# A change to a kernel

A Trainium2 kernel in raw Bass. Each change is traced through the code before it is run; then its result is given, and at the end why.

## The inputs

From the reference program:

~~~python
kernel_name = 'mk_gnn_resnorm_d4_gnn_r8_680c00'
~~~

The reference program's inputs, by name, type and shape:

~~~text
x: float32 [12500, 32]
src: int32 [412500]
dst: int32 [412500]
edge_attr_16: float32 [412500, 16]
edge_attr_3: float32 [412500, 3]
edge_weight: float32 [412500]
L0_gnn_w1a: float32 [48, 96]
L0_gnn_b1a: float32 [96]
L0_gnn_w1b: float32 [96, 96]
L0_gnn_b1b: float32 [96]
L0_gnn_w2a: float32 [128, 48]
L0_gnn_b2a: float32 [48]
L0_gnn_w2b: float32 [48, 32]
L0_gnn_b2b: float32 [32]
L3_gnn_w1: float32 [1, 64]
L3_gnn_b1: float32 [64]
L3_gnn_w2: float32 [64, 384]
L3_gnn_b2: float32 [384]
~~~

## The kernel

This version passes the check below. Parts that the changes do not touch are left out, as marked.

~~~python
import math
import concourse.bass as bass
from concourse import mybir
from contextlib import ExitStack
F32 = mybir.dt.float32
BF16 = mybir.dt.bfloat16
FP8 = mybir.dt.float8e4
I32 = mybir.dt.int32
U8 = mybir.dt.uint8
ALU = mybir.AluOpType
ACT = mybir.ActivationFunctionType
AX = mybir.AxisListType
N, EDGES, D = 12500, 412500, 32
P = 128
NB = (N + P - 1) // P
NPAD = NB * P
LAST = N - (NB - 1) * P
EP = P
G = 10
GE = G * EP
E = -(-EDGES // (2 * GE)) * (2 * GE)
COLS = E // EP
NG = E // GE
PAIRS = NG // 2
DE, DI, DH = 16, 48, 96
HID = 64
STEPS, ALPHA = 10, 0.1
EPS = 1e-5
CB = 7
CW = CB * P
HW = CW // 2
NCH = NB // CB
HH = 14
HG = NB // HH
PLANE = NCH * HG * P * HH * CW
SPARE = -(-PLANE // (1 << 19)) << 19
DIGITS = 5
BATCH = 30
KPAD = EP * (COLS + 20)
NODE_BITS = 14
DST_MASK = (1 << NODE_BITS) - 1
DIV_CB = (9363, 16)
DIV_HH = (4682, 16)
TESTS = [48, 64, 128, 512, 2048, 8192, 32768, 131072]
NT = len(TESTS)
def view(ap, offset, dims):
    return bass.AP(ap.tensor, ap.offset + offset, [list(ap.ap[0])] + [list(d) for d in dims])
def plane_part(plane, u):
    parts = plane[0:PLANE, :].rearrange("(u p n) o -> u p (n o)", u=NCH * HG, p=P)
    return parts[bass.ds(u, 1), :, :].rearrange("a p n -> (a p) n")
def await_alone(eng, passed, sem, value):
    eng.wait_ge(sem, value)
    eng.sem_inc(passed, 1)
class Build:
    pass
def build(nc, io, out):
    ctx = ExitStack()
    with ctx:
        k = Build()
        k.io, k.out = io, out
        def sem(name):
            return ctx.enter_context(nc.semaphore(name))
        def sb(name, shape, dt, stack=ctx):
            return stack.enter_context(nc.sbuf_tensor(name, shape, dt))
        def pb(name, shape, dt, stack):
            return stack.enter_context(nc.psum_tensor(name, shape, dt))
        k.sem, k.sb, k.pb = sem, sb, pb
        def dram(name, shape, dt):
            return nc.dram_tensor(name, shape, dt, kind="Internal").ap()
# ... lines 70 to 77 left out
        k.passed_pool, k.passed_pe, k.passed_dve = sem("passed_pool"), sem("passed_pe"), sem("passed_dve")
        k.x = sb("x", [P, NB, D], F32)
        k.iota = sb("iota", [P, P], F32)
# ... lines 81 to 95 left out
def prepare(nc, k, s):
    sb, pb, sem, io = k.sb, k.pb, k.sem, k.io
    iota_i = sb("iota_i", [P, 2, P], I32, s)
    pcol = sb("pcol", [P, 1], F32, s)
    dst = sb("dst_i", [EP, COLS], I32, s)
# ... lines 101 to 107 left out
    mult = view(ta[:], 0, [[1, COLS]]).bitcast(F32)
# ... lines 109 to 113 left out
    GR = 3
    RP = NG // GR
# ... lines 116 to 120 left out
    xin = [sb(f"l0_xin{m}", [EP, G, DI], F32, s) for m in range(2)]
# ... lines 122 to 142 left out
    with nc.Block() as block:
        @block.sync
        def _(sp):
            sp.dma_start(dst[:], resident(io["dst"])).then_inc(edges_loaded, 16)
            sp.dma_start(src[:], resident(io["src"])).then_inc(edges_loaded, 16)
            sp.dma_start(dst_g[:], io["dst"].rearrange("(p g c) -> p g c", p=RP, g=GR)).then_inc(ranges_loaded, 16)
            sp.wait_ge(minus_ready, 1)
            for at in (0, KPAD + E):
# ... lines 151 to 175 left out
            with sp.Fori(1, bound + 1) as far:
                for n in range(2):
# ... lines 178 to 181 left out
                    sp.wait_ge(near_used, far * 2 + (NT - 2 + n))
                    sp.dma_start(near[n][:], resident(k.keys_d[bass.ds(at, E)])).then_inc(near_loaded[n], 16)
        @block.gpsimd
        def _(pool):
            pool.iota(iota_i[:, 0, :], [[1, P]], base=0, channel_multiplier=0).then_inc(iota_done, 1)
            pool.iota(iota_i[:, 1, 0:1], [[0, 1]], base=0, channel_multiplier=1).then_inc(iota_done, 1)
            def gather(i, m, first):
                n = i + 1
                await_alone(pool, k.passed_pool, idx_loaded[m], n * 16)
                if not first:
                    await_alone(pool, k.passed_pool, xin_stored[m], i * 16)
                for j in range(G):
                    pool.indirect_dma_start(xin[m][:, j, 0:D], None, io["x"],
                                            bass.IndirectOffsetOnAxis(idx[m][:, j:j + 1], 0)).then_inc(gathered[m], 16)
            for m in range(2):
                gather(0, m, True)
# ... lines 198 to 200 left out
            pool.wait_ge(dst_used, 1)
            pool.iota(number[:], [[1, COLS]], base=0, channel_multiplier=COLS).then_inc(iota_done, 1)
            with pool.Fori(PAIRS // 4, PAIRS) as i:
                for m in range(2):
                    gather(i, m, False)
        @block.scalar
        def _(act):
            def load(i, m):
                act.dma_start(idx[m][:], k.idx_view[bass.ds(i * 2 + m, 1), :, :].rearrange("a p j -> (a p) j")).then_inc(idx_loaded[m], 16)
                act.dma_start(view(ea[m][:], 0, [[1, G * DE]]), ea_view[bass.ds(i * 2 + m, 1), :, :].rearrange("a p j -> (a p) j")).then_inc(ea_loaded[m], 16)
            def group(i, m, first, last):
                if not (last and m == 1):
                    load(i + m, 1 - m)
                if not first:
                    act.wait_ge(xin_stored[m], i * 16)
                act.wait_ge(ea_loaded[m], (i + 1) * 16)
                nc.scalar.copy(xin[m][:, :, D:DI], ea[m][:]).then_inc(ea_copied, 1)
                act.wait_ge(gathered[m], (i + 1) * (16 * G))
                act.wait_ge(ea_copied, i * 2 + (m + 1))
                act.dma_start(k.xin_d[bass.ds(i * 2 + m, 1), :, :].rearrange("a p j -> (a p) j"),
                              view(xin[m][:], 0, [[1, G * DI]])).then_inc(xin_stored[m], 16)
            load(0, 0)
            for m in range(2):
# ... lines 224 to 238 left out
        def _(dve):
# ... lines 240 to 250 left out
            dve.drain()
            tt(key[:], tb[:], dst[:], ALU.bitwise_or).then_inc(key_ready, 1)
            nc.vector.tensor_copy(near[0][:].bitcast(F32), dst[:]).then_inc(packed_ready, 1)
            pair = view(near[1][:].bitcast(BF16), 0, [[2, COLS]])
            pair_hi = view(near[1][:].bitcast(BF16), 1, [[2, COLS]])
# ... lines 256 to 321 left out
            def over_partitions(n, count):
                dve.wait_ge(tests_turned, n)
                nc.vector.tensor_reduce(row[0:count, 16:17], tp[0:count, :], AX.X, ALU.max).then_inc(best_ready, 1)
                dve.wait_ge(best_turned, n)
# ... lines 326 to 368 left out
            for d in range(1, DIGITS):
                dve.drain()
                nc.vector.scalar_tensor_tensor(row[0:1, 0:1], tp[0:1, 0:1], float(16 ** d), row[0:1, 0:1], ALU.is_ge, ALU.add)
            dve.drain()
            nc.vector.tensor_copy(k.ctl[0:1, 1:2], row[0:1, 0:1])
# ... lines 374 to 377 left out
            def digit(d):
                ts(tb[:], key[:], 4 * d, 15, ALU.logical_shift_right, ALU.bitwise_and)
                dve.drain()
                nc.vector.tensor_copy(k.digit[:, d, :].bitcast(FP8), tb[:], saturate=False)
                dve.drain()
            digit(0)
            for d in range(1, DIGITS):
                with dve.If(planes > d):
                    digit(d)
        @block.tensor
        def _(pe):
            for n, count in ((1, NT + 1), (2, 1)):
                pe.wait_ge(tests_ready, n)
                nc.tensor.matmul(tp[0:count, :], tests[:, 0:count], k.ident[:], start=True, stop=True).then_inc(tests_turned, 1)
                pe.wait_ge(best_ready, n)
                nc.tensor.matmul(tp[0:1, 0:count], row[0:count, 16:17], k.ident[0:count, 0:count], start=True, stop=True).then_inc(best_turned, 1)
def fill_nodes(nc, dve, nodes, iota):
    nc.vector.tensor_copy(nodes[:, 0:P], iota[0:EP, :])
    done = P
    while done < NPAD:
        more = min(done, NPAD - done)
        dve.drain()
        nc.vector.tensor_scalar(nodes[:, done:done + more], nodes[:, 0:more], float(done), None, ALU.add)
        done += more
class Visits:
    def __init__(self, nc, k, s, psum, name, rows):
        self.nc, self.k, self.name, self.rows = nc, k, name, rows
        self.nodes = k.sb(f"{name}_nodes", [EP, NPAD], F32, s)
        self.onehot = k.sb(f"{name}_onehot", [EP, 2, G, P], F32, s)
        self.total = k.sb(f"{name}_total", [rows, NPAD + P], F32, s)
        self.ps = k.pb(f"{name}_visit_ps", [rows, 2, 512], F32, psum)
        self.onehot_ready = k.sem(f"{name}_onehot_ready")
        self.product_done = k.sem(f"{name}_product_done")
        self.added = k.sem(f"{name}_added")
        self.rows_free = k.sem(f"{name}_rows_free")
        self.zero = k.sb(f"{name}_zero", [1, P], F32, s)
        self.zero_ready = k.sem(f"{name}_zero_ready")
    def start_dve(self, dve):
        nc = self.nc
        nc.vector.memset(self.zero[:], 0.0).then_inc(self.zero_ready, 1)
        nc.vector.memset(self.total[:], 0.0)
        fill_nodes(nc, dve, self.nodes, self.k.iota)
        dve.drain().then_inc(self.added, 1)
        self.count = dve.alloc_register(f"{self.name}_visits_dve")
        self.before = dve.alloc_register(f"{self.name}_block_before")
        dve.reg_mov(self.count, 0)
        dve.reg_mov(self.before, NB)
    def start_pe(self, pe):
        pe.wait_ge(self.zero_ready, 1)
        self.nc.tensor.matmul(self.ps[:, 1, 0:P], self.zero[0:1, 0:self.rows], self.zero[0:1, :],
                              start=True, stop=True).then_inc(self.product_done, 1)
        self.count_pe = pe.alloc_register(f"{self.name}_visits_pe")
        pe.reg_mov(self.count_pe, 0)
    def blocks(self, eng, g):
        table = self.k.table
        first = eng.value_load(table[0:1, 0, bass.ds(g, 1)], min_val=0, max_val=NB - 1)
        end = eng.value_load(table[0:1, 1, bass.ds(g, 1)], min_val=1, max_val=NB)
        return first, end
    def add(self, dve, v):
        at = dve.snap(self.before, min_val=0, max_val=NB)
        dve.wait_ge(self.product_done, v + 1)
        dve.wait_ge(self.added, v + 1)
        part = self.total[:, bass.ds(at * P, P)]
        self.nc.vector.tensor_tensor(part, part, view(self.ps[:], ((v + 1) % 2) * 512, [[1, P]]), ALU.add).then_inc(self.added, 1)
    def group_dve(self, dve, g, dst):
        first, end = self.blocks(dve, g)
        with dve.Fori(first, end) as b:
            v = dve.snap(self.count, min_val=0, max_val=NG * NB)
            self.nc.vector.tensor_tensor(view(self.onehot[:], (v % 2) * (G * P), [[P, G], [1, P]]),
                                         view(dst, 0, [[1, G], [0, P]]),
                                         view(self.nodes[:], b * P, [[0, G], [1, P]]),
                                         ALU.is_equal).then_inc(self.onehot_ready, 1)
            self.add(dve, v)
            dve.reg_mov(self.before, b)
            dve.reg_add(self.count, self.count, 1)
    def finish_dve(self, dve):
        self.add(dve, dve.snap(self.count, min_val=0, max_val=NG * NB))
    def group_pe(self, pe, g, rows):
        first, end = self.blocks(pe, g)
        with pe.Fori(first, end):
            v = pe.snap(self.count_pe, min_val=0, max_val=NG * NB)
            pe.wait_ge(self.onehot_ready, v + 1)
            pe.wait_ge(self.added, v + 1)
            for j in range(G):
                mm = self.nc.tensor.matmul(view(self.ps[:], (v % 2) * 512, [[1, P]]), rows(j),
                                           view(self.onehot[:], (v % 2) * (G * P) + j * P, [[1, P]]),
                                           start=(j == 0), stop=(j == G - 1))
            mm.then_inc(self.product_done, 1)
            pe.reg_add(self.count_pe, self.count_pe, 1)
        pe.drain().then_inc(self.rows_free, 1)
def layer_norm(nc, dve, act, k, y, scratch, mean, var, sems, turn):
    squares_ready, root_ready = sems
    per_node = lambda a: view(a[:], 0, [[1, NB], [0, D]])
    if dve is not None:
        nc.vector.tensor_reduce(mean[:], y[:], AX.X, ALU.add)
        dve.drain()
        nc.vector.tensor_scalar(mean[:], mean[:], 1.0 / D, None, ALU.mult)
        dve.drain()
        nc.vector.tensor_tensor(y[:], y[:], per_node(mean), ALU.subtract)
        dve.drain()
        nc.vector.tensor_tensor(scratch[:], y[:], y[:], ALU.mult)
        dve.drain()
        nc.vector.tensor_reduce(var[:], scratch[:], AX.X, ALU.add)
        dve.drain()
        nc.vector.tensor_scalar(var[:], var[:], 1.0 / D, EPS, ALU.mult, ALU.add).then_inc(squares_ready, 1)
        dve.wait_ge(root_ready, turn)
        nc.vector.reciprocal(var[:], var[:])
        dve.drain()
        nc.vector.tensor_tensor(y[:], y[:], per_node(var), ALU.mult)
        dve.drain()
    else:
        act.wait_ge(squares_ready, turn)
        nc.scalar.sqrt(var[:], var[:]).then_inc(root_ready, 1)
def edge_network(nc, k, s):
    sb, pb, sem, io = k.sb, k.pb, k.sem, k.io
    M1 = DH + 1
    xin = [sb(f"e_xin{m}", [EP, G, DI], F32, s) for m in range(2)]
    dst = [sb(f"e_dst{m}", [EP, G], F32, s) for m in range(2)]
    split = [sb(f"e_split{m}", [EP, G, 2], BF16, s) for m in range(2)]
    hist_lo = sb("hist_lo", [EP, G, P], BF16, s)
    hist_hi = sb("hist_hi", [EP, G, NB], BF16, s)
    iota_h = sb("iota_h", [EP, P], BF16, s)
    xt = sb("xt", [DI + 1, 2, GE], F32, s)
    hid = [sb(f"e_hidden{m}", [EP, G, M1], F32, s) for m in range(2)]
    w1a = sb("w1a", [DI + 1, DH], F32, s)
    w1b = sb("w1b", [M1, M1], F32, s)
    count_row = sb("count_row", [M1, DH], F32, s)
    w2x = sb("w2x", [D, DI], F32, s)
    w2g = sb("w2g", [DH, DI], F32, s)
    b2a = sb("b2a", [DI, 1], F32, s)
    w2b = sb("w2b", [DI + 1, D], F32, s)
    stage_i = [sb(f"stage_i{m}", [EP, BATCH], I32, s) for m in range(2)]
    stage_v = [sb(f"stage_v{m}", [EP, BATCH], U8, s) for m in range(2)]
    weights_zero, weights_loaded = sem("e_weights_zero"), sem("e_weights_loaded")
    loaded = [sem(f"e_loaded{m}") for m in range(2)]
    group_read = sem("e_group_read")
    xt_ready, xt_evac, h_ready, h_evac = (sem("e_" + x) for x in ("xt_ready", "xt_evac", "h_ready", "h_evac"))
    hist_ready, hist_done = sem("hist_ready"), sem("hist_done")
    staged = [sem(f"staged{m}") for m in range(2)]
    stored = [sem(f"digits_stored{m}") for m in range(2)]
    cleared, clear_ready = sem("cleared"), sem("clear_ready")
    SUB = [(0, 4), (4, 4), (8, 2)]
    HT = 5
    zeros = sb("e_zeros", [P, CW], U8, s)
    RC = 135
    rel = sb("rel", [EP, RC, 3], F32, s)
    square = sb("rel_square", [EP, RC, 3], F32, s)
    norm = sb("rel_norm", [EP, RC], F32, s)
    unit = sb("rel_unit", [EP, RC, 5], F32, s)
    rel_loaded, unit_stored, unit_ready, norm_ready, root_ready = (sem(x) for x in (
        "rel_loaded", "unit_stored", "unit_ready", "norm_ready", "rel_root_ready"))
    with ExitStack() as q:
        vis = Visits(nc, k, s, q, "e", M1)
        xt_ps = pb("xt_ps", [DI, 3, 512], F32, q)
        h_ps = pb("h_ps", [EP, 2, 512], F32, q)
        last_ps = pb("e_last_ps", [P, 512], F32, q)
        hist_ps = last_ps[:, 0:NB]
        node_pe, node_act, node_dve = node_network(
            nc, k, vis, w1b, count_row, w2x, w2g, b2a, w2b, s,
            (xt_ps[0:D, 0:2, :], h_ps[0:M1, :, :], vis.ps[0:DH, :, :], last_ps[:, P:512]))
        with nc.Block() as block:
            @block.gpsimd
            def _(pool):
                planes = pool.value_load(k.ctl[0:1, 1:2], min_val=1, max_val=DIGITS)
                pool.wait_ge(clear_ready, 1)
                batches = COLS // BATCH
                def store_plane(d):
                    def batch(i, m, first):
                        if not first:
                            await_alone(pool, k.passed_pool, stored[m], pool.snap(issued[m], min_val=16 * BATCH, max_val=1 << 24))
                        at = (i * 2 + m) * BATCH
                        nc.gpsimd.tensor_copy(stage_i[m][:], k.index[:, bass.ds(at, BATCH)]).then_inc(staged[m], 1)
                        nc.gpsimd.tensor_copy(stage_v[m][:], k.digit[:, d, bass.ds(at, BATCH)]).then_inc(staged[m], 1)
                        pool.reg_add(turns[m], turns[m], 2)
                        await_alone(pool, k.passed_pool, staged[m], pool.snap(turns[m], min_val=2, max_val=1 << 24))
                        for j in range(BATCH):
                            pool.indirect_dma_start(k.planes[d], bass.IndirectOffsetOnAxis(stage_i[m][:, j:j + 1], 0),
                                                    stage_v[m][:, j:j + 1], None).then_inc(stored[m], 16)
                        pool.reg_add(issued[m], issued[m], 16 * BATCH)
# ... lines 557 to 566 left out
                for d in range(1, DIGITS):
                    with pool.If(planes > d):
                        with pool.Fori(0, NCH * HG * HH) as u:
                            part = k.planes[d][0:PLANE, :].rearrange("(u p n) o -> u p (n o)", p=P, n=CW)[bass.ds(u, 1), :, :]
                            pool.dma_start(part.rearrange("a p n -> (a p) n"), zeros[:]).then_inc(cleared, 16)
                        pool.wait_ge(cleared, NCH * HG * HH * 16 * d)
                        store_plane(d)
                for m in range(2):
                    await_alone(pool, k.passed_pool, stored[m], pool.snap(issued[m], min_val=16 * BATCH, max_val=1 << 24))
            @block.sync
            def _(sp):
# ... lines 578 to 585 left out
                def columns(a, c, width):
                    return a.rearrange("(p e) f -> p (e f)", p=EP)[:, bass.ds(c * (RC * width), RC * width)]
                sp.dma_start(view(rel[:], 0, [[1, RC * 3]]), columns(io["edge_attr_3"], 0, 3)).then_inc(rel_loaded, 16)
                with sp.Fori(1, COLS // RC) as c:
# ... lines 590 to 594 left out
                def load(i, m, first):
                    g = i * 2 + m
                    if not first:
                        sp.wait_ge(group_read, g - 1)
                        sp.wait_ge(xt_ready, g * 3 - 3)
                    def part(a):
                        return a[bass.ds(g, 1), :, :].rearrange("a p c -> (a p) c")
                    sp.dma_start(view(xin[m][:], 0, [[1, G * DI]]), part(k.xin_d)).then_inc(loaded[m], 16)
                    sp.dma_start(dst[m][:], part(k.dst_d.rearrange("(g p c) -> g p c", p=EP, c=G))).then_inc(loaded[m], 16)
                    sp.dma_start(view(split[m][:], 0, [[1, 2 * G]]),
                                 part(k.hist_d.rearrange("(g p c) t -> g p (c t)", p=EP, c=G))).then_inc(loaded[m], 16)
                for m in range(2):
                    load(0, m, True)
                with sp.Fori(1, PAIRS) as i:
                    for m in range(2):
                        load(i, m, False)
                sp.wait_ge(unit_stored, COLS // RC * 16)
            @block.tensor
            def _(pe):
                def group(i, m, first):
                    n = i * 2 + m
                    pe.wait_ge(loaded[m], (i + 1) * 48)
                    for b, (t0, tn) in enumerate(SUB):
                        if not first:
                            await_alone(pe, k.passed_pe, xt_evac, n * 3 + (b - 2))
                        for t in range(t0, t0 + tn):
                            mm = nc.tensor.transpose(xt_ps[:, b, (t - t0) * EP:(t - t0 + 1) * EP], xin[m][:, t, :],
                                                     k.ident[0:EP, 0:EP])
                        mm.then_inc(xt_ready, 1)
                    for b in range(2):
                        pe.wait_ge(xt_evac, n * 3 + (2 + b))
                        if not first:
                            pe.wait_ge(h_evac, n * 2 + (b - 1))
                        for t in range(HT):
                            mm = nc.tensor.matmul(h_ps[:, b, t * DH:(t + 1) * DH],
                                                  xt[:, m, (b * HT + t) * EP:(b * HT + t + 1) * EP], w1a[:],
                                                  start=True, stop=True)
                        mm.then_inc(h_ready, 1)
                    if not first:
                        pe.wait_ge(h_evac, n * 2)
                        vis.group_pe(pe, n - 1, lambda j: hid[1 - m][:, j, :])
                    pe.wait_ge(hist_ready, n + 1)
                    for j in range(G):
                        mm = nc.tensor.matmul(hist_ps, hist_lo[:, j, :], hist_hi[:, j, :], start=False,
                                              stop=False, skip_group_check=True)
                    mm.then_inc(hist_done, 1)
                pe.wait_ge(weights_loaded, 16 * 9)
                vis.start_pe(pe)
                nc.tensor.matmul(hist_ps, vis.zero[0:1, :], vis.zero[0:1, 0:NB], start=True, stop=False,
                                 skip_group_check=True)
                group(0, 0, True)
                group(0, 1, False)
                with pe.Fori(1, PAIRS) as i:
                    for m in range(2):
                        group(i, m, False)
                pe.wait_ge(h_evac, 2 * NG)
                vis.group_pe(pe, NG - 1, lambda j: hid[1][:, j, :])
                pe.wait_ge(xt_evac, 3 * NG)
                node_pe(pe)
            @block.scalar
            def _(act):
                with act.Fori(0, COLS // RC) as c:
                    act.wait_ge(norm_ready, c + 1)
                    nc.scalar.sqrt(norm[:], norm[:]).then_inc(root_ready, 1)
                act.wait_ge(weights_zero, 1)
                def group(i, m, first):
                    n = i * 2 + m
                    for b, (t0, tn) in enumerate(SUB):
                        act.wait_ge(xt_ready, n * 3 + (b + 1))
                        nc.scalar.copy(xt[0:DI, m, t0 * EP:(t0 + tn) * EP], xt_ps[:, b, 0:tn * EP]).then_inc(xt_evac, 1)
                    for b in range(2):
                        act.wait_ge(h_ready, n * 2 + (b + 1))
                        if not first and b == 0:
                            act.wait_ge(vis.rows_free, n - 1)
                        nc.scalar.activation(hid[m][:, b * HT:(b + 1) * HT, 0:DH],
                                             view(h_ps[:], b * 512, [[DH, HT], [1, DH]]), ACT.Relu).then_inc(h_evac, 1)
                for m in range(2):
                    group(0, m, True)
                with act.Fori(1, PAIRS) as i:
                    for m in range(2):
                        group(i, m, False)
                node_act(act)
            @block.vector
            def _(dve):
                tt = nc.vector.tensor_tensor
                nc.vector.memset(zeros[:].bitcast(I32), 0).then_inc(clear_ready, 1)
                for a in (w1b, count_row):
                    nc.vector.memset(a[:], 0.0)
                for a in (xt, w2b, *hid):
                    nc.vector.memset(a[:], 1.0)
                dve.drain()
                nc.vector.memset(w1b[DH:M1, DH:M1], 1.0)
                nc.vector.memset(count_row[DH:M1, :], 1.0)
                nc.vector.tensor_copy(iota_h[:], k.iota[0:EP, :])
                dve.drain().then_inc(weights_zero, 1)
                vis.start_dve(dve)
                def directions(c, first):
                    dve.wait_ge(rel_loaded, (c + 1) * 16)
                    tt(square[:], rel[:], rel[:], ALU.mult)
                    dve.drain()
                    nc.vector.tensor_reduce(norm[:], square[:], AX.X, ALU.add).then_inc(norm_ready, 1)
                    dve.wait_ge(root_ready, c + 1)
                    nc.vector.reciprocal(norm[:], norm[:])
                    dve.drain()
                    if not first:
                        dve.wait_ge(unit_stored, c * 16)
                    for to, frm, n in ((0, 1, 2), (2, 0, 1), (3, 1, 2)):
                        tt(unit[:, :, to:to + n], rel[:, :, frm:frm + n], view(norm[:], 0, [[1, RC], [0, n]]), ALU.mult)
                    dve.drain().then_inc(unit_ready, 1)
                directions(0, True)
                with dve.Fori(1, COLS // RC) as c:
                    directions(c, False)
                def group(i, m, first):
                    n = i * 2 + m
                    dve.wait_ge(loaded[m], (i + 1) * 48)
                    if not first:
                        dve.wait_ge(hist_done, n)
                    tt(hist_lo[:], view(split[m][:], 0, [[2, G], [0, P]]), view(iota_h[:], 0, [[0, G], [1, P]]), ALU.is_equal)
                    tt(hist_hi[:], view(split[m][:], 1, [[2, G], [0, NB]]), view(iota_h[:], 0, [[0, G], [1, NB]]),
                       ALU.is_equal).then_inc(hist_ready, 1)
                    vis.group_dve(dve, n, dst[m][:])
                    dve.drain().then_inc(group_read, 1)
                group(0, 0, True)
                group(0, 1, False)
                with dve.Fori(1, PAIRS) as i:
                    for m in range(2):
                        group(i, m, False)
                vis.finish_dve(dve)
                dve.wait_ge(hist_done, NG)
                nc.vector.tensor_copy(view(k.small[:], 1, [[2, NB]]), hist_ps)
                node_dve(dve)
STRIPS = P // D
HALVES = [(0, 4 * P), (4 * P, CW - 4 * P)]
def node_network(nc, k, vis, w1b, count_row, w2x, w2g, b2a, w2b, s, banks):
    sb, pb, sem = k.sb, k.pb, k.sem
    M1 = DH + 1
    stage = sb("x_stage", [P, CB, D], F32, s)
    x_t = sb("x_t", [D, CW], F32, s)
    agg = sb("agg_t", [M1, CW], F32, s)
    inv = sb("inv_count", [DH, CW], F32, s)
    h2 = sb("h2", [DI + 1, CW], F32, s)
    names = ("staged", "turned", "turned_copied", "sums", "sums_copied", "counts", "mean", "h2", "h2_copied", "out", "taken")
    (staged, turned, turned_copied, sums_ready, sums_copied, counts_ready, mean_ready, h2_ready, h2_copied,
# ... lines 738 to 740 left out
    def node_pe(pe):
        pe.wait_ge(sums_final, 1)
        def chunk(c, first):
            await_alone(pe, k.passed_pe, staged, c + 1)
            for j in range(CB):
                mm = nc.tensor.transpose(x_ps[:, j // 4, (j % 4) * P:(j % 4 + 1) * P], stage[:, j, :], k.ident[:])
            mm.then_inc(turned, 1)
            for b, (at, n) in enumerate(HALVES):
                mm = nc.tensor.matmul(a_ps[:, b, 0:n], w1b[:], vis.total[:, bass.ds(c * CW + at, n)], start=True, stop=True)
            mm.then_inc(sums_ready, 1)
            pe.wait_ge(sums_copied, c + 1)
            for b, (at, n) in enumerate(HALVES):
                mm = nc.tensor.matmul(c_ps[:, b, 0:n], count_row[:], agg[:, at:at + n], start=True, stop=True)
            mm.then_inc(counts_ready, 1)
            if not first:
                pe.wait_ge(taken, c)
            for j in range(CB):
                mm = nc.tensor.matmul(o_ps[:, CB * D + j:CB * D + j + 1], agg[:, j * P:(j + 1) * P],
                                      k.ident[0:M1, DH:M1], start=True, stop=True)
            mm.then_inc(counts_ready, 1)
            pe.wait_ge(mean_ready, c + 1)
            pe.wait_ge(turned_copied, c + 1)
            for b, (at, n) in enumerate(HALVES):
                nc.tensor.matmul(a_ps[0:DI, b, 0:n], w2g[:], agg[0:DH, at:at + n], start=True, stop=False)
                mm = nc.tensor.matmul(a_ps[0:DI, b, 0:n], w2x[:], x_t[:, at:at + n], start=False, stop=True)
            mm.then_inc(h2_ready, 1)
            pe.wait_ge(h2_copied, c + 1)
            for j in range(CB):
                mm = nc.tensor.matmul(o_ps[:, j * D:(j + 1) * D], h2[:, j * P:(j + 1) * P], w2b[:], start=True, stop=True)
            mm.then_inc(out_ready, 1)
        chunk(0, True)
        with pe.Fori(1, NCH) as c:
            chunk(c, False)
    def node_act(act):
        act.wait_ge(ones_ready, 1)
        def chunk(c, first):
            if not first:
                act.wait_ge(taken, c)
            nc.scalar.copy(stage[:], k.x[:, bass.ds(c * CB, CB), :]).then_inc(staged, 1)
            act.wait_ge(turned, c + 1)
            for b, (at, n) in enumerate(HALVES):
# ... lines 782 to 811 left out
def propagate(nc, k, s):
    sb, pb, sem = k.sb, k.pb, k.sem
# ... lines 814 to 831 left out
    with ExitStack() as q:
        prod = [pb(f"p_prod{m}", [P, 2, 512], F32, q) for m in range(2)]
        back = [pb(f"p_back{m}", [P, CB * D], F32, q) for m in range(2)]
        with nc.Block() as block:
            def each_chunk(eng, u, planes, body):
                with eng.Fori(0, planes) as d:
                    with eng.Fori(0, NCH // 2) as c2:
                        n = eng.snap(u, min_val=0, max_val=passes * DIGITS * NCH)
                        body(n, d, c2)
                        eng.reg_add(u, u, 1)
# ... lines 842 to 846 left out
                def load_plane(d):
                    with sp.Fori(0, NCH // 2) as c2:
                        n = sp.snap(u, min_val=0, max_val=passes * DIGITS * NCH)
                        for m in range(2):
                            for h in range(HG):
                                sp.wait_ge(a_used, n * (2 * HG) + (HG * m + h + 1))
                                sp.dma_start(view(slots[h][:], 0, [[1, HH * CW]]),
                                             plane_part(k.planes[d], c2 * (2 * HG) + (m * HG + h))).then_inc(a_loaded[h], 16)
                        sp.reg_add(u, u, 1)
# ... lines 856 to 864 left out
            def _(pe):
# ... lines 866 to 870 left out
                def product(n, m, source, p=None):
                    pe.wait_ge(product_copied, n * 2 + (m + 1))
                    for h in range(HG):
                        if p is not None:
                            await_alone(pe, k.passed_pe, parts_ready, p * HG + (h + 1))
                        await_alone(pe, k.passed_pe, a_loaded[h], n * 32 + 16 * (m + 1))
                        for j in range(HH):
                            for r in range(3):
                                for w in range(2):
# ... lines 880 to 882 left out
                                    mm = nc.tensor.matmul(prod[m][rows, w, 0:HW], source[:, h * HH + j, r * D:(r + 1) * D],
                                                          slots[h][:, j, w * HW:(w + 1) * HW].bitcast(FP8),
                                                          start=(unit < STRIPS), stop=(unit >= NB * 3 - STRIPS),
                                                          tile_position=(0, strip * D))
                        mm.then_inc(a_used, 1)
                    pe.drain().then_inc(product_ready, 1)
                def turn_back(n, d, m):
                    pe.wait_ge(product_copied, n * 2 + (m + 3))
                    pe.wait_ge(taken, n * 2 + (m + 1))
                    for j in range(CB):
                        mm = nc.tensor.matmul(back[m][:, j * D:(j + 1) * D], turned[:, m, j * P:(j + 1) * P],
                                              select[:, bass.ds(d * D, D)], start=True, stop=True)
                    mm.then_inc(summed, 1)
                def one_pass(p, source):
                    with pe.Fori(0, planes) as d:
# ... lines 898 to 923 left out
                def body(n, d, c2):
                    for m in range(2):
                        act.wait_ge(product_ready, n * 2 + (m + 1))
                        act.wait_ge(summed, n * 2 + (m + 1))
                        nc.scalar.copy(view(turned[:], m * CW, [[HW, 2], [1, HW]]),
                                       view(prod[m][:], 0, [[512, 2], [1, HW]])).then_inc(product_copied, 1)
# ... lines 930 to 935 left out
            def _(dve):
# ... lines 937 to 947 left out
                of_src = view(norms[:], 1, [[2, NB], [0, D]])
                def split(frm, to):
                    for r in range(3):
                        nc.vector.tensor_copy(to(r), frm)
                        if r < 2:
                            dve.drain()
                            tt(frm, frm, to(r), ALU.subtract)
                            dve.drain()
# ... lines 956 to 970 left out
                def new_f(c):
                    part = view(agg[:], c * (CB * D), [[1, CB * D]])
                    dve.drain()
                    tt(view(agg[:], c * (CB * D), [[D, CB], [1, D]]), view(agg[:], c * (CB * D), [[D, CB], [1, D]]),
                       view(norms[:], c * (2 * CB), [[2, CB], [0, D]]), ALU.mult)
                    dve.drain()
                    nc.vector.scalar_tensor_tensor(chunk_f[:], part, 1.0 - ALPHA, view(tenth[:], c * (CB * D), [[1, CB * D]]),
                                                   ALU.mult, ALU.add)
                    dve.drain()
                    nc.vector.tensor_copy(part, chunk_zero[:])
                def next_parts(to):
                    def finish(c):
                        new_f(c)
                        f = view(chunk_f[:], 0, [[D, CB], [1, D]])
                        tt(f, f, view(norms[:], c * (2 * CB) + 1, [[2, CB], [0, D]]), ALU.mult)
                        dve.drain()
                        split(f, lambda r: view(to[:], c * (CB * 3 * D) + r * D, [[3 * D, CB], [1, D]]))
                    return finish
                def into_x(c):
                    new_f(c)
                    part = view(k.x[:], c * (CB * D), [[1, CB * D]])
                    tt(part, part, chunk_f[:], ALU.add)
                def all_parts():
                    dve.drain()
                    split(agg[:], lambda r: parts[0][:, :, r * D:(r + 1) * D])
                    dve.drain()
                    nc.vector.memset(agg[:], 0.0)
# ... lines 998 to 1022 left out
def tensor_messages(nc, k, s):
    sb, pb, sem, io = k.sb, k.pb, k.sem, k.io
    U = 8
# ... lines 1026 to 1028 left out
    RD = 6 * U * U
# ... lines 1030 to 1036 left out
    dst = [sb(f"m_dst{m}", [EP, G], F32, s) for m in range(2)]
    kept = [sb(f"m_dst_kept{m}", [EP, G], F32, s) for m in range(2)]
    unit = [sb(f"m_unit{m}", [EP, G, 5], F32, s) for m in range(2)]
    FX = 8 * U
# ... lines 1041 to 1043 left out
    RW = 2 * U + 1
    FIRST, LONG = U * RW, 2 * U * RW
    PW = 5 * U * RW
    SUMMED = D * (U + 1)
# ... lines 1048 to 1050 left out
    nodes = sb("m_nodes", [EP, NPAD], F32, s)
    onehot = [sb(f"m_onehot{m}", [EP, G, P], F32, s) for m in range(3)]
# ... lines 1053 to 1069 left out
    RB = 2
    NBAT = G // RB
    BETWEEN = (1, 0, 0)
    onehot_ready, difference_ready = sem("m_onehot_ready"), sem("m_difference_ready")
    def blocks(eng, g):
        first = eng.value_load(k.table[0:1, 0, bass.ds(g, 1)], min_val=0, max_val=NB - 1)
        end = eng.value_load(k.table[0:1, 1, bass.ds(g, 1)], min_val=1, max_val=NB)
        return first, end
    with ExitStack() as q:
        r_ps = pb("radial_ps", [EP, 2, RB, 512], F32, q)
        v_ps = pb("m_visit_ps", [P, 3, 512], F32, q)
        with nc.Block() as block:
            @block.gpsimd
            def _(pool):
                def gather(i, m, first):
                    await_alone(pool, k.passed_pool, idx_loaded[m], (i + 1) * 16)
                    if not first:
                        await_alone(pool, k.passed_pool, copied, i * 2 + (m - 1))
                    for j in range(G):
                        pool.indirect_dma_start(src[m][:, j, :], None, k.x3_d,
                                                bass.IndirectOffsetOnAxis(idx[m][:, j:j + 1], 0)).then_inc(gathered[m], 16)
                def features(n, turn, m, first):
                    mul = lambda to, a, b: nc.gpsimd.tensor_tensor(to, a, b, ALU.mult).then_inc(pool_step, 1)
                    shifted = lambda at: view(cyclic[m][:], at, [[5 * U, G], [5, U], [1, 3]])
                    r_o = lambda at: view(unit[m][:], at, [[5, G], [0, U], [1, 3]])
                    await_alone(pool, k.passed_pool, loaded[m], turn * 48)
                    if not first:
                        await_alone(pool, k.passed_pool, features_ready, n)
                    await_alone(pool, k.passed_pool, copied, n + 1)
                    mul(pool_t[0][:], shifted(0), r_o(0))
                    mul(pool_t[1][:], shifted(2), r_o(1))
                    mul(pool_t[2][:], shifted(1), r_o(2))
                    part = lambda i: view(pool_t[0][:], i, [[3 * U, G], [3, U]])
                    s_out = view(feat[m][:], U, [[FX, G], [1, U]])
                    await_alone(pool, k.passed_pool, pool_step, n * 5 + 3)
                    nc.gpsimd.tensor_tensor(s_out, part(0), part(1), ALU.add).then_inc(pool_step, 1)
                    nc.gpsimd.tensor_tensor(view(feat[m][:], 3 * U, [[FX, G], [1, U], [2 * U, 3]]), pool_t[1][:], pool_t[2][:],
                                            ALU.subtract).then_inc(pool_step, 1)
                    await_alone(pool, k.passed_pool, pool_step, n * 5 + 5)
                    nc.gpsimd.tensor_tensor(s_out, s_out, part(2), ALU.add).then_inc(features_ready, 1)
                gather(0, 0, True)
# ... lines 1111 to 1119 left out
            def _(sp):
# ... lines 1121 to 1124 left out
                def load_indices(g, turn, m, first):
                    if not first:
                        sp.wait_ge(gathered[m], turn * (16 * G))
                    sp.dma_start(idx[m][:], k.idx_view[bass.ds(g, 1), :, :].rearrange("a p j -> (a p) j")).then_inc(idx_loaded[m], 16)
                def load(g, m, first):
                    if not first:
                        sp.wait_ge(hid_ready, g - 1)
                        sp.wait_ge(onehot_ready, g - 1)
                        sp.wait_ge(rows_ready, g - 1)
                    part = lambda a: a[bass.ds(g, 1), :, :].rearrange("a p c -> (a p) c")
                    sp.dma_start(edge_w[m][:], bass.AP(io["edge_weight"].tensor, g * GE, [[0, HID], [1, GE]])).then_inc(loaded[m], 16)
                    sp.dma_start(dst[m][:], part(k.dst_d.rearrange("(g p c) -> g p c", p=EP, c=G))).then_inc(loaded[m], 16)
                    sp.dma_start(view(unit[m][:], 0, [[1, 5 * G]]),
                                 part(k.dir_d.rearrange("(g p c) t -> g p (c t)", p=EP, c=G))).then_inc(loaded[m], 16)
# ... lines 1139 to 1157 left out
            def _(act):
                act.wait_ge(w_loaded, 64)
                act.wait_ge(w_ready, 2)
                def group(i, m, first):
# ... lines 1162 to 1173 left out
                    nc.scalar.copy(cyclic[m][:, :, :, 0:3], f1)
                    nc.scalar.copy(cyclic[m][:, :, :, 3:5], view(src[m][:], U, [[D, G], [3, U], [1, 2]])).then_inc(copied, 1)
                    block, _ = blocks(act, n)
                    if not first:
                        act.wait_ge(rows_free, n - 1)
                    if not (first and m == 0):
                        act.wait_ge(onehot_ready, n)
                    for j in range(G):
                        last = nc.scalar.activation(difference[:, j, :], nodes[:, bass.ds(block * P, P)], ACT.Abs,
                                                    bias=dst[m][:, j:j + 1], scale=-1.0)
                    last.then_inc(difference_ready, 1)
                    act.wait_ge(difference_ready, n + 1)
                    nc.scalar.activation(onehot[m][:], difference[:], ACT.Relu, bias=one[:, 0:1], scale=-1.0).then_inc(onehot_ready, 1)
                for m in range(2):
                    group(0, m, True)
# ... lines 1189 to 1193 left out
            def _(pe):
# ... lines 1195 to 1201 left out
                def radial(n, m, b, first):
                    half = (m * NBAT + b) % 2
                    if not (first and b < 2):
                        pe.wait_ge(r_used, n * NBAT + (b - 1))
                    for t in range(RB):
                        mm = nc.tensor.matmul(r_ps[:, half, t, 0:RD], hid[m][:, b * RB + t, :], w2[:], start=True, stop=True)
                    mm.then_inc(r_ready, 1)
                def product(v, one, m, tiles):
                    for j in tiles:
                        mm = nc.tensor.matmul(view(v_ps[:], (v % 3) * 512, [[U + 1, D], [1, U + 1]]), onehot[one][:, j, :],
                                              view(prod[m][:], j * PW + FIRST, [[RW, D], [1, U + 1]]),
                                              start=(j == 0), stop=(j == G - 1))
                    if G - 1 in tiles:
                        mm.then_inc(product_done, 1)
                        pe.reg_add(count, count, 1)
                def visit_number():
                    return pe.snap(count, min_val=0, max_val=NG * NB)
                def further_visits(n, m):
                    first, end = blocks(pe, n)
                    with pe.If(end - first > 1):
                        with pe.Fori(first + 1, end):
                            x = pe.snap(extras, min_val=0, max_val=NG * NB)
                            pe.wait_ge(extra_ready, x + 1)
                            pe.reg_add(extras, extras, 1)
                            v = visit_number()
                            await_alone(pe, k.passed_pe, added, v + 2)
                            product(v, 2, m, range(G))
                    pe.drain().then_inc(rows_free, 1)
                def group(n, m):
# ... lines 1231 to 1233 left out
                    for b in range(NBAT):
                        radial(n, m, b, False)
                        if b == 1:
                            pe.wait_ge(rows_ready, n)
                            pe.wait_ge(onehot_ready, n)
                            await_alone(pe, k.passed_pe, added, v + 2)
                        if b >= 1:
                            tiles = range(done, G if b == NBAT - 1 else done + BETWEEN[b - 1])
# ... lines 1242 to 1251 left out
                pe.wait_ge(rows_ready, NG)
                pe.wait_ge(onehot_ready, NG)
                v = visit_number()
                await_alone(pe, k.passed_pe, added, v + 2)
                product(v, 1, 1, range(G))
                further_visits(NG - 1, 1)
            @block.vector
            def _(dve):
# ... lines 1260 to 1288 left out
                def add(v, drained=False):
                    at = dve.snap(block_2, min_val=0, max_val=NB)
                    bank = ((v + 1) % 3) * 512
                    if not drained:
                        dve.drain()
                    await_alone(dve, k.passed_dve, product_done, v + 1)
                    red(visit[:], view(v_ps[:], bank, [[U + 1, D], [1, U + 1]]), AX.X, ALU.add)
                    dve.drain()
                    part = view(sums[:], at * D, [[1, D]])
                    tt(part, part, visit[:], ALU.add).then_inc(added, 1)
                    dve.reg_mov(block_2, block_1)
                def one_hot(to, m, b):
                    return tt(to[:], view(kept[m][:], 0, [[1, G], [0, P]]), view(nodes[:], b * P, [[0, G], [1, P]]), ALU.is_equal)
                def visits(m, drained=False):
# ... lines 1303 to 1306 left out
                    with dve.If(end - block > 1):
                        with dve.Fori(block + 1, end) as b:
                            v = dve.snap(count, min_val=0, max_val=NG * NB)
                            dve.wait_ge(product_done, dve.snap(extra_used, min_val=2, max_val=NG * NB))
                            one_hot(onehot[2], m, b).then_inc(extra_ready, 1)
                            add(v)
                            dve.reg_mov(block_1, b)
# ... lines 1314 to 1367 left out
_INPUTS = ["x", "src", "dst", "edge_attr_16", "edge_attr_3", "edge_weight",
           "L0_gnn_w1a", "L0_gnn_b1a", "L0_gnn_w1b", "L0_gnn_b1b", "L0_gnn_w2a", "L0_gnn_b2a", "L0_gnn_w2b", "L0_gnn_b2b",
           "L3_gnn_w1", "L3_gnn_b1", "L3_gnn_w2", "L3_gnn_b2"]
def kernel(**inputs):
# ... lines 1372 to 1381 left out
    for name in _INPUTS:
# ... lines 1383 to 1386 left out
        io[name] = nc.dram_tensor(f"in_{name}", a.shape, mybir.dt.from_np(a.dtype), kind="ExternalInput").ap()
    out = nc.dram_tensor("out_x", (N, D), F32, kind="ExternalOutput").ap()
# ... lines 1389 to 1392 left out
~~~

## The check

Each version is built for the chip and then run in the instruction-level simulator with its race detector on. The run must end, and the outputs must be finite and agree with the reference within bounds. A version can fail by a data race, a semaphore race, a deadlock, NaN or inf, wrong values, a read of memory that it has not written, or a refusal by the build. The simulator fills memory that was never written with NaN and refuses most reads of bytes that still belong to an earlier tile. The race detector takes semaphore waits and drains, with what follows from them, as order. Queue order serves between TensorE's matmuls and transposes, except in the row-tile case below; on another engine it does not order a compute instruction's write after an earlier compute instruction's read, whatever the distance. It also counts as data races, when nothing orders them, two engines on one PSUM bank and 32-partition quadrant, reads included; two matmuls from different row tiles of one tiling mode into one bank and quadrant; and two Pool instructions in which different Q7 cores both read or both write the same 16 partitions, the cores being counted from each operand's start partition. A wait on an engine's compute instruction covers its earlier compute instructions. Most reads of SBUF or PSUM bytes last written under another tensor's name are refused, padding included.

## Change 1, to the kernel above

~~~diff
--- before.py
+++ after.py
@@ -402,7 +402,7 @@
 class Visits:
     def __init__(self, nc, k, s, psum, name, rows):
         self.nc, self.k, self.name, self.rows = nc, k, name, rows
-        self.nodes = k.sb(f"{name}_nodes", [EP, NPAD], F32, s)
+        self.bases = k.sb(f"{name}_bases", [EP, NB], F32, s)
         self.onehot = k.sb(f"{name}_onehot", [EP, 2, G, P], F32, s)
         self.total = k.sb(f"{name}_total", [rows, NPAD + P], F32, s)
         self.ps = k.pb(f"{name}_visit_ps", [rows, 2, 512], F32, psum)
@@ -416,7 +416,8 @@
         nc = self.nc
         nc.vector.memset(self.zero[:], 0.0).then_inc(self.zero_ready, 1)
         nc.vector.memset(self.total[:], 0.0)
-        fill_nodes(nc, dve, self.nodes, self.k.iota)
+        nc.vector.tensor_scalar(self.bases[:], self.k.iota[0:EP, 0:NB], float(P), None, ALU.mult)
+        nc.vector.tensor_copy(self.iota_ps, self.k.iota[0:EP, :])
         dve.drain().then_inc(self.added, 1)
         self.count = dve.alloc_register(f"{self.name}_visits_dve")
         self.before = dve.alloc_register(f"{self.name}_block_before")
@@ -443,10 +444,11 @@
         first, end = self.blocks(dve, g)
         with dve.Fori(first, end) as b:
             v = dve.snap(self.count, min_val=0, max_val=NG * NB)
-            self.nc.vector.tensor_tensor(view(self.onehot[:], (v % 2) * (G * P), [[P, G], [1, P]]),
-                                         view(dst, 0, [[1, G], [0, P]]),
-                                         view(self.nodes[:], b * P, [[0, G], [1, P]]),
-                                         ALU.is_equal).then_inc(self.onehot_ready, 1)
+            self.nc.vector.scalar_tensor_tensor(view(self.onehot[:], (v % 2) * (G * P), [[P, G], [1, P]]),
+                                                view(dst, 0, [[1, G], [0, P]]),
+                                                self.bases[:, bass.ds(b, 1)],
+                                                view(self.iota_ps, 0, [[0, G], [1, P]]),
+                                                ALU.subtract, ALU.is_equal).then_inc(self.onehot_ready, 1)
             self.add(dve, v)
             dve.reg_mov(self.before, b)
             dve.reg_add(self.count, self.count, 1)
@@ -496,7 +498,6 @@
     split = [sb(f"e_split{m}", [EP, G, 2], BF16, s) for m in range(2)]
     hist_lo = sb("hist_lo", [EP, G, P], BF16, s)
     hist_hi = sb("hist_hi", [EP, G, NB], BF16, s)
-    iota_h = sb("iota_h", [EP, P], BF16, s)
     xt = sb("xt", [DI + 1, 2, GE], F32, s)
     hid = [sb(f"e_hidden{m}", [EP, G, M1], F32, s) for m in range(2)]
     w1a = sb("w1a", [DI + 1, DH], F32, s)
@@ -532,6 +533,7 @@
         h_ps = pb("h_ps", [EP, 2, 512], F32, q)
         last_ps = pb("e_last_ps", [P, 512], F32, q)
         hist_ps = last_ps[:, 0:NB]
+        vis.iota_ps = last_ps[:, 3 * P:4 * P]
         node_pe, node_act, node_dve = node_network(
             nc, k, vis, w1b, count_row, w2x, w2g, b2a, w2b, s,
             (xt_ps[0:D, 0:2, :], h_ps[0:M1, :, :], vis.ps[0:DH, :, :], last_ps[:, P:512]))
@@ -685,7 +687,6 @@
                 dve.drain()
                 nc.vector.memset(w1b[DH:M1, DH:M1], 1.0)
                 nc.vector.memset(count_row[DH:M1, :], 1.0)
-                nc.vector.tensor_copy(iota_h[:], k.iota[0:EP, :])
                 dve.drain().then_inc(weights_zero, 1)
                 vis.start_dve(dve)
                 def directions(c, first):
@@ -709,8 +710,8 @@
                     dve.wait_ge(loaded[m], (i + 1) * 48)
                     if not first:
                         dve.wait_ge(hist_done, n)
-                    tt(hist_lo[:], view(split[m][:], 0, [[2, G], [0, P]]), view(iota_h[:], 0, [[0, G], [1, P]]), ALU.is_equal)
-                    tt(hist_hi[:], view(split[m][:], 1, [[2, G], [0, NB]]), view(iota_h[:], 0, [[0, G], [1, NB]]),
+                    tt(hist_lo[:], view(split[m][:], 0, [[2, G], [0, P]]), view(vis.iota_ps, 0, [[0, G], [1, P]]), ALU.is_equal)
+                    tt(hist_hi[:], view(split[m][:], 1, [[2, G], [0, NB]]), view(vis.iota_ps, 0, [[0, G], [1, NB]]),
                        ALU.is_equal).then_inc(hist_ready, 1)
                     vis.group_dve(dve, n, dst[m][:])
                     dve.drain().then_inc(group_read, 1)
~~~

### Trace

1. The diff in order, no judgement yet.
   - `Visits.__init__`: `nodes` [128, 12544] F32 gives way to `bases` [128, 98] F32.
   - `start_dve`: `fill_nodes` goes. A `tensor_scalar` writes `bases` = iota * 128, and a `tensor_copy` writes `self.iota_ps` from `k.iota`.
   - `group_dve`: the one-hot becomes `scalar_tensor_tensor(dst, bases[:, b], iota_ps, subtract, is_equal)`.
   - `edge_network`: SBUF tensor `iota_h` [128,128] BF16 goes, with its copy. `vis.iota_ps = last_ps[:, 3 * P:4 * P]` is added.
   - `group` on the Vector engine: `hist_lo` and `hist_hi` now compare with `vis.iota_ps`.

2. Space. `nodes` took 12544 * 4 = 50176 bytes per partition, `bases` takes 392, and `iota_h` frees 256. SBUF use falls. No PSUM tensor is added, since `last_ps` [128, 512] F32 already fills its bank. This closes.

3. Arithmetic of the one-hot. Does the new form give the same matrix? The old value compared `dst` with `b*128 + p`, if `nodes` holds 0..12543. The new value is `(dst - 128*b) == p`. For b = 0, dst = 5: 5 - 0 = 5, column 5. For b = 50, dst = 6405: 6405 - 6400 = 5, column 5. For b = 97, dst = 12499: 12499 - 12416 = 83, column 83. All integers stay below 2^24, so fp32 is exact. A dst outside the block gives a negative number or one of at least 128, which matches nothing. The values close.

4. Legality of operands. The output and `dst` are in SBUF, the scalar `self.bases[:, bass.ds(b, 1)]` is a [128, 1] fp32 pointer, and the second tensor is in PSUM. The Trainium skill's PSUM page allows a VectorE instruction at most one tensor input from PSUM, and here there is exactly one. The write into PSUM is fp32, a 4-byte dtype. For the histogram, `split` is BF16 in SBUF and `iota_ps` is F32 in PSUM, again one PSUM input. `view(self.iota_ps, ...)` works on an AP with `.tensor`, `.offset` and `.ap`, with offset 384 and unit step. Starts are all at partition 0. No refusal shows.

5. Who writes the new bytes, and before which read? `vis.iota_ps` is bound right after `last_ps`, before the block runs. The `tensor_copy` in `start_dve` is followed by `dve.drain().then_inc(self.added, 1)`, and the readers in `group(0, 0, True)` come later on the same engine. `bases` is covered by that same drain. `k.iota` belongs to the outer context. Written before read on this engine, so this closes.

6. Do other users of the bank overwrite columns 384..511? `hist_ps` covers columns 0..97. The node network receives `last_ps[:, P:512]`, and its `o_ps` uses columns up to `CB*D + CB` = 231, which is 128..358 of the bank if `o_ps` is that slice (its binding is not fully printed). The `start=True` matmul clears written bits over the bank but leaves data. So the iota values survive as bytes.

7. Does anything order the two engines on the bank itself at the start? The Tensor engine runs `pe.wait_ge(weights_loaded, 16 * 9)`, then `pe.wait_ge(self.zero_ready, 1)`, the `vis.ps` matmul, then `matmul(hist_ps, vis.zero..., start=True, stop=False)`. `zero_ready` is raised by the first memset of `start_dve`, ahead of the memset of `total`, the `bases` instruction and the copy to `iota_ps`. The weight loads follow `weights_zero` at the latest, and that is raised by the drain before `vis.start_dve(dve)`. Neither wait covers the copy. The opening matmul writes bank `last_ps`, all four quadrants, and the copy writes the same bank and quadrants from the Vector engine. Could an order run the other way? The Vector engine waits for nothing from the Tensor engine before the copy. The pair is unordered.

8. First group. The Vector engine's `group(0, 0, True)` waits on `loaded[0]` >= 48 and skips `hist_done`. `hist_lo` then reads `iota_ps` with no wait covering the opening `hist_ps` matmul. The `product_done` of `start_pe` is attached to the matmul before it, so even that value says nothing of the later one.

9. Steady state, n = 0. `hist_hi` raises `hist_ready` to 1. The Tensor engine waits `hist_ready >= 1` and issues ten accumulating matmuls into `hist_ps`. Meanwhile the Vector engine goes straight on to `vis.group_dve(dve, 0, ...)`, whose one-hot reads `iota_ps` in the same bank. The next Vector wait on this stream, `product_done >= v + 1`, stands after the one-hot. Nothing separates them.

10. Middle trip, n = 100. The Vector engine waits `hist_done >= 100`, which orders `hist_lo` and `hist_hi` after histogram 99. It raises `hist_ready` to 101, which frees histogram 100 on the Tensor engine, and at once reads `iota_ps` for visit v. The Tensor engine may be at those ten matmuls, since `group_pe(99)` needs only one-hots already made and `added` of earlier visits. Last trip, n = NG - 1: the same pair again. Before the change the one-hot read only SBUF, and no Vector access to `last_ps` is printed before `dve.wait_ge(hist_done, NG)`.

11. Is disjointness of columns a defence? 0..97 against 384..511 share no byte, but the PSUM page of the Trainium skill says a TensorE write and a VectorE access on one bank and 32-partition quadrant collide, whatever the columns. Both operands span 128 partitions, so all four quadrants are shared. The check counts this as a data race.

12. Semaphore counts. `onehot_ready` still rises once per visit, `added` starts at 1 from the drain, and `weights_zero` and `hist_ready` are unchanged. No wait was removed with `fill_nodes` except its internal drains. No deadlock or semaphore race shows.

13. Weighing. Values, space, legality and initialisation close. The bank conflict does not: the opening `hist_ps` matmul against the `iota_ps` copy is unordered from the start, and each group repeats one between the histogram matmuls and the one-hot. The forecast is a data race by PSUM bank conflict on `last_ps`.

Verdict before the run: it fails with a data race (chance of passing: 3 in 100).

### Result

The version failed with a data race.

~~~text
PsumBankConflict: PSUM bank conflict (core 0): PE WRITE(e_last_ps) and the earlier DVE WRITE(e_last_ps) both use PSUM bank 7, partitions 0-31, and nothing orders them: the earlier instruction is DVE instruction #364 and engine PE is only synchronized with DVE instructions through #361.
Prior Instruction I-4095 : DVE TensorCopy out=[dt.float32@e_last_ps_set+384:[[512, 128], [1, 128]]] in=[dt.float32@iota_set:[[128, 128], [1, 128]]] 
Current Instruction I-3173 :  PE Matmult out=[dt.float32@e_last_ps_set:[[512, 128], [1, 98]]] in=[dt.float32@e_zero_set:[[128, 1], [1, 98]], dt.float32@e_zero_set:[[128, 1], [1, 128]]] start_tensor_calc=True stop_tensor_calc=False tile_size=(32, 128) tile_position=(0, 0) 
~~~

## Trying a fix

Step 7: DVE #364 is the `iota_ps` copy, PE's matmul the `hist_ps` opener; synchronization through #361 excludes the copy. Steps 8–10 repeat it. `vis.ps`, `xt_ps`, `h_ps`, `last_ps` fill all eight banks with PE targets, so every iota reader needs SBUF; `k.iota` serves.

~~~diff
--- before.py
+++ after.py
@@ -418,5 +418,4 @@
         nc.vector.memset(self.total[:], 0.0)
         nc.vector.tensor_scalar(self.bases[:], self.k.iota[0:EP, 0:NB], float(P), None, ALU.mult)
-        nc.vector.tensor_copy(self.iota_ps, self.k.iota[0:EP, :])
         dve.drain().then_inc(self.added, 1)
         self.count = dve.alloc_register(f"{self.name}_visits_dve")
@@ -448,5 +447,5 @@
                                                 view(dst, 0, [[1, G], [0, P]]),
                                                 self.bases[:, bass.ds(b, 1)],
-                                                view(self.iota_ps, 0, [[0, G], [1, P]]),
+                                                view(self.k.iota[:], 0, [[0, G], [1, P]]),
                                                 ALU.subtract, ALU.is_equal).then_inc(self.onehot_ready, 1)
             self.add(dve, v)
@@ -534,5 +533,4 @@
         last_ps = pb("e_last_ps", [P, 512], F32, q)
         hist_ps = last_ps[:, 0:NB]
-        vis.iota_ps = last_ps[:, 3 * P:4 * P]
         node_pe, node_act, node_dve = node_network(
             nc, k, vis, w1b, count_row, w2x, w2g, b2a, w2b, s,
@@ -711,6 +709,6 @@
                     if not first:
                         dve.wait_ge(hist_done, n)
-                    tt(hist_lo[:], view(split[m][:], 0, [[2, G], [0, P]]), view(vis.iota_ps, 0, [[0, G], [1, P]]), ALU.is_equal)
-                    tt(hist_hi[:], view(split[m][:], 1, [[2, G], [0, NB]]), view(vis.iota_ps, 0, [[0, G], [1, NB]]),
+                    tt(hist_lo[:], view(split[m][:], 0, [[2, G], [0, P]]), view(k.iota[:], 0, [[0, G], [1, P]]), ALU.is_equal)
+                    tt(hist_hi[:], view(split[m][:], 1, [[2, G], [0, NB]]), view(k.iota[:], 0, [[0, G], [1, NB]]),
                        ALU.is_equal).then_inc(hist_ready, 1)
                     vis.group_dve(dve, n, dst[m][:])
~~~

No Vector access to `last_ps` remains before `hist_done` reaches NG, so the opening and repeated conflicts go. `k.iota` already held the values that were copied, and `bases` keeps its drain. No count or wait changes, SBUF still drops `nodes` and `iota_h`, and all operands start at partition 0. The residual risk is a later fault hidden by the early stop, such as the F32 iota against BF16 `split`, though equal small integers compare exactly. Chance of passing: 92 in 100.

The patched version passed the check.

The pass confirms that with the table read from `k.iota` no conflict is left; it was not run on a chip. The patch cures the fault and adds no order. It gives up the PSUM table but keeps `bases` and the removal of `nodes` and `iota_h`. "every iota reader needs SBUF" is too strong: `xt_ps` takes three of the eight banks, and reusing two under tighter `xt_evac` waits could free one.

## Why change 1 failed

The rule that decides is the check's: two engines on one PSUM bank and 32-partition quadrant need an order, even when their columns are disjoint. In the passing kernel the table lay in SBUF, and Vector read `hist_ps` only after `dve.wait_ge(hist_done, NG)`. Where such accesses overlap on a chip, the Trainium skill's PSUM page reports `PSUM_COLLISION`, wrong reads and mostly dropped writes.

The trace in hindsight. The forecast was right. Step 7 decided it, and step 11 gave the bank rule. Step 7's remark on when the weight loads start rests on left-out lines, but the message bears out that no wait of the Tensor engine covers the copy. Step 6's `o_ps` placement rests on a binding not printed and does not carry the verdict. The message does not name the pairs of steps 8 to 10, but they follow from the printed waits.

To carry over. When a constant read by the Vector engine moves into a spare part of a PSUM bank, list every access by another engine to that bank in the same 32-partition quadrants, and find an order, by waits or drains, between each of them and every new write or read, whatever the columns. Where the other engine waits for the new access, check that the semaphore is raised by that access, by a later compute instruction of its engine, or at or behind a drain or wait that covers the access, not by an earlier instruction.
